# A change to a kernel

A Trainium2 kernel in raw Bass. Each change is traced through the code before it is run; then its result is given, and at the end why.

## The inputs

From the reference program:

~~~python
kernel_name = 'mk_adaln_d2_jaxref_r8_d8c63c'
~~~

The reference program's inputs, by name, type and shape:

~~~text
L0_attn_x: float32 [16, 256, 128]
L0_attn_Wattn: float32 [128, 384]
L0_attn_battn: float32 [384]
L0_attn_Wproj: float32 [128, 128]
L0_attn_bproj: float32 [128]
L0_attn_embk: float32 [128, 8]
L0_attn_embv: float32 [128, 8]
L0_ffn_gate_w: float32 [128, 8]
L0_ffn_c_fc: float32 [8, 128, 512]
L0_ffn_fc_bias: float32 [8, 1, 512]
L0_ffn_c_proj: float32 [8, 512, 128]
L0_ffn_proj_bias: float32 [8, 1, 128]
L0_c: float32 [16, 128]
L0_wmod: float32 [128, 768]
L1_attn_wq: float32 [128, 128]
L1_attn_bq: float32 [128]
L1_attn_wk: float32 [128, 128]
L1_attn_bk: float32 [128]
L1_attn_wv: float32 [128, 128]
L1_attn_bv: float32 [128]
L1_attn_wo: float32 [128, 128]
L1_attn_bo: float32 [128]
L1_attn_wi1: float32 [64, 128]
L1_attn_bi1: float32 [64]
L1_attn_wi2: float32 [1, 64]
L1_attn_bi2: float32 [1]
L1_ffn_Wr: float32 [128, 8]
L1_ffn_br: float32 [8]
L1_ffn_Wi: float32 [8, 128, 512]
L1_ffn_bi: float32 [8, 512]
L1_ffn_Wg: float32 [8, 128, 512]
L1_ffn_bg: float32 [8, 512]
L1_ffn_Wo: float32 [8, 512, 128]
L1_ffn_bo: float32 [8, 128]
L1_ffn_gamma: float32 [8, 128]
L1_ffn_beta: float32 [8, 128]
L1_c: float32 [16, 128]
L1_wmod: float32 [128, 768]
~~~

## The kernel

This version passes the check below. Parts that the changes do not touch are left out, as marked.

~~~python
from contextlib import ExitStack
import concourse.bass as bass
from concourse import mybir
ALU = mybir.AluOpType
ACT = mybir.ActivationFunctionType
AX = mybir.AxisListType
F32 = mybir.dt.float32
I32 = mybir.dt.int32
U32 = mybir.dt.uint32
BF16 = mybir.dt.bfloat16
P = 128
B, T, C, H = 16, 256, 128, 16
HD = C // H
NTOK = B * T
NT = NTOK // P
CH = 512
NCH = NTOK // CH
# ... lines 18 to 22 left out
TB = 8
TILES = T // TB
HALVES = 2 * B
E = 8
def view(ap, offset, dims):
    return bass.AP(ap.tensor, ap.offset + offset, [list(ap.ap[0])] + dims)
def wait(eng, sem, value):
    if isinstance(value, int) and value <= 0:
        return
    eng.wait_ge(sem, value)
def phase_semaphore(nc, k, name):
    sem = nc.alloc_semaphore(name)
    k.semaphores.append(sem)
    return sem
# ... lines 37 to 41 left out
class Chain:
    def __init__(self, eng, sem):
        self.eng, self.sem, self.n = eng, sem, 0
    def __call__(self, ins):
        self.n += 1
        ins.then_inc(self.sem, 1)
        self.eng.wait_ge(self.sem, self.n)
def norm_phase(nc, k, name, layer, which, beside, r=None):
    shift_i, scale_i = 3 * which, 3 * which + 1
    with ExitStack() as ctx:
        def sb(n, s, dt=F32):
            return ctx.enter_context(nc.sbuf_tensor(n + name, s, dt))
        def sem(n):
            return phase_semaphore(nc, k, n + name)
# ... lines 56 to 67 left out
        back, h_ready = sem("back"), sem("h_ready")
        block = ctx.enter_context(nc.Block())
# ... lines 70 to 174 left out
def spread(sp, a, b, paced=None):
# ... lines 176 to 192 left out
def open_phase(nc, d, k, a):
    with ExitStack() as ctx:
        def sb(n, s, dt=F32):
            return ctx.enter_context(nc.sbuf_tensor(n, s, dt))
        def sem(n):
            return phase_semaphore(nc, k, n)
# ... lines 199 to 218 left out
        x_in = [sem(f"x_in{i}") for i in range(NCH)]
        cond_in, w_in, emb_in, line_out, table_in = (sem(n) for n in ("cond_in", "w_in0", "emb_in", "line_out", "table_in"))
        wmod_in = [sem(f"wmod_in{l}") for l in range(2)]
        ident_ready, iota_ready = sem("ident_ready"), sem("iota_ready")
        pool_step, dve_step = sem("pool_step0"), sem("dve_step0")
# ... lines 224 to 226 left out
        rstd_ready, shift_ready, norm_done, back, h_ready = (sem(n) for n in ("rstd_ready0", "shift_ready0", "norm_done0", "back0", "h_ready0"))
# ... lines 228 to 232 left out
        block = ctx.enter_context(nc.Block())
        EARLY = 4
        @block.sync
        def _(sp):
# ... lines 237 to 266 left out
            for t in range(2 * TB):
                at = 2 * TB - 1 - t
# ... lines 269 to 281 left out
        def _(pool):
            step = Chain(pool, pool_step)
            step(pool.memset(k.ident[:, :], 0.0))
            pool.affine_select(out=k.ident[:, :], in_=k.ident[:, :], compare_op=ALU.not_equal, fill=1.0, base=0,
                               pattern=[[-1, P]], channel_multiplier=1).then_inc(ident_ready, 1)
# ... lines 287 to 290 left out
            pool.affine_select(out=flip[:, :], in_=flip[:, :], compare_op=ALU.not_equal, fill=1.0, base=1 - P,
                               pattern=[[1, P]], channel_multiplier=1).then_inc(flip_ready, 1)
# ... lines 293 to 295 left out
            def band(out, pattern, width):
                step(pool.affine_select(out=out, in_=out, compare_op=ALU.is_ge, fill=0.0, base=0,
                                        pattern=pattern, channel_multiplier=1))
                step(pool.affine_select(out=out, in_=out, compare_op=ALU.is_ge, fill=0.0, base=width - 1,
                                        pattern=[[-s, n] for s, n in pattern], channel_multiplier=-1))
# ... lines 301 to 308 left out
            for p in range(4):
                q = view(a.head_rows[QUADRANT * p:QUADRANT * (p + 1), 0, :], 0, [[HD, 4], [1, HD]])
                step(pool.affine_select(out=q, in_=q, compare_op=ALU.is_ge, fill=0.0, base=0,
                                        pattern=[[-TB, 4], [0, HD]], channel_multiplier=1))
                step(pool.affine_select(out=q, in_=q, compare_op=ALU.is_ge, fill=0.0, base=TB - 1,
                                        pattern=[[TB, 4], [0, HD]], channel_multiplier=-1))
            step(pool.memset(a.own_query[:, :, :], 0.0))
            for p in range(4):
                for h in range(4):
                    q = a.own_query[QUADRANT * p:QUADRANT * (p + 1), p, :]
                    step(pool.affine_select(out=q, in_=q, compare_op=ALU.not_equal, fill=1.0, base=-TB * h,
                                            pattern=[[-1, TB]], channel_multiplier=1))
            step(pool.memset(a.query_ones[:, :, :, :], 0.0))
            for p in range(4):
                q = a.query_ones[QUADRANT * p:QUADRANT * (p + 1), :, :, :]
                step(pool.affine_select(out=q, in_=q, compare_op=ALU.not_equal, fill=1.0, base=0,
                                        pattern=[[-TB, 4], [0, 4], [-1, TB]], channel_multiplier=1))
# ... lines 326 to 328 left out
            step(pool.affine_select(out=own, in_=own, compare_op=ALU.is_ge, fill=0.0, base=-3 * HD,
                                    pattern=[[-4 * HD, 4], [HD, 4]], channel_multiplier=1))
            step(pool.affine_select(out=own, in_=own, compare_op=ALU.is_ge, fill=0.0, base=4 * HD - 1,
                                    pattern=[[4 * HD, 4], [-HD, 4]], channel_multiplier=-1))
            step(pool.memset(a.fold[:, :, :], 0.0))
            m = view(a.fold[:, 0, :], 0, [[5 * HD, 4], [1, HD]])
            for r in range(P // HD):
                step(pool.affine_select(out=m, in_=m, compare_op=ALU.not_equal, fill=1.0, base=-HD * r,
                                        pattern=[[0, 4], [-1, HD]], channel_multiplier=1))
# ... lines 338 to 352 left out
        def _(pe):
            def rows_in(n):
# ... lines 355 to 545 left out
def rel_attention_phase(nc, k, a):
    with ExitStack() as ctx:
        def sb(n, s, dt=F32):
            return ctx.enter_context(nc.sbuf_tensor(n, s, dt))
        def sem(n):
            return phase_semaphore(nc, k, n)
# ... lines 552 to 568 left out
        inv_copied, y_ready, projd, gated, added = (sem(n) for n in ("inv_copied", "y_ready", "projd", "gated", "added"))
        summed, inv_ready, inv_spread, inv_turned = (sem(n) for n in ("summed", "inv_ready", "inv_spread", "inv_turned"))
        folded = sem("folded")
        block = ctx.enter_context(nc.Block())
        PAIRS = NP * B
        STEPS = PAIRS + NP + 1
        def exists(m):
            return 0 <= m < PAIRS
# ... lines 577 to 604 left out
        def _(sp):
            for b in range(2, B):
                if b % 2 == 0:
                    sp.wait_ge(a.q_out[b // 2], 16)
                sp.wait_ge(a.rel_ready, b - 1)
                spread(sp, a, b, score)
# ... lines 611 to 658 left out
        def _(pe):
            def scores(m):
# ... lines 661 to 674 left out
                for s in range(2):
                    for hp in range(2):
                        for i in range(4):
                            for z in range(2):
                                tile = 4 * (2 * j + s) + i
                                near = slice(max(0, TB * tile - NREL), TB * (tile + 1))
                                at = T + TB * z - TB * tile
# ... lines 682 to 782 left out
        def _(dve):
# ... lines 784 to 798 left out
            def normalize(b):
# ... lines 800 to 803 left out
                dve.tensor_tensor(y_T[:, b % 2, :], ps_y[:, 0, :], inv_y[:, :], ALU.mult).then_inc(y_ready, 1)
# ... lines 805 to 818 left out
        def _(act):
# ... lines 820 to 836 left out
            def gate(b):
                act.wait_ge(projd, b + 1)
                wait(act, added, b - 1)
                act.activation(upd[:, b % 2, :], ps_y[:, 0, :], ACT.Identity, scale=k.mod[:, 0, 2, b:b + 1],
                               bias=a.gate_bias[:, b:b + 1]).then_inc(gated, 1)
# ... lines 842 to 854 left out
KEPT = max(1, int(T * 0.3))
def sparse_loads(sp, d, a):
    def column(name, n):
        return d[name].rearrange("(p o) -> p o", o=1)[0:n, :]
    for i, name in enumerate(("wq", "wk", "wv", "wo")):
        sp.dma_start(a.w_rows[:, i, :], d["L1_attn_" + name]).then_inc(a.w_in, 16)
    sp.dma_start(a.wi1_rows[:, :], d["L1_attn_wi1"]).then_inc(a.w_in, 16)
    sp.dma_start(a.bq[:, :], column("L1_attn_bq", P), allow_slow_non_contiguous=True).then_inc(a.w_in, 16)
    sp.dma_start(a.bo[:, :], column("L1_attn_bo", P), allow_slow_non_contiguous=True).then_inc(a.w_in, 16)
    sp.dma_start(a.bi1[:, :], column("L1_attn_bi1", C // 2), allow_slow_non_contiguous=True).then_inc(a.w_in, 16)
    sp.dma_start(a.wi2[:, :], d["L1_attn_wi2"].rearrange("o p -> p o"), allow_slow_non_contiguous=True).then_inc(a.w_in, 16)
    sp.dma_start(a.bi2[:, :], bass.AP(d["L1_attn_bi2"].tensor, 0, [[0, P], [1, 1]]),
                 allow_slow_non_contiguous=True).then_inc(a.w_in, 16)
    for i, name in enumerate(("bk", "bv")):
        sp.dma_start(a.bkv[:, i * C:(i + 1) * C],
# ... lines 870 to 875 stand in the diff
            return ctx.enter_context(nc.sbuf_tensor(n, s, dt))
        def sem(n):
            return phase_semaphore(nc, k, n)
# ... lines 879 to 885 stand in the diff
        stats = sb("stats1", [P, NT, 6])
        moments = sb("moments1", [P, NT, 2])
        std, rstd, shift = sb("std1", [P, NT]), sb("rstd1", [P, NT]), sb("shift1", [P, NT])
        normed = sb("normed1", [P, 2, CH])
# ... lines 890 to 892 left out
        imp_col = sb("imp_col", [P, NT])
# ... lines 894 to 897 left out
        ps_q = ctx.enter_context(nc.psum_tensor("ps_q1", [P, CH], F32))
        ps_kv = ctx.enter_context(nc.psum_tensor("ps_kv1", [P, CH], F32))
        ps_i = ctx.enter_context(nc.psum_tensor("ps_i1", [P, CH], F32))
        ps_col = ctx.enter_context(nc.psum_tensor("ps_col1", [P, CH], F32))
# ... lines 902 to 909 stand in the diff
        block = ctx.enter_context(nc.Block())
# ... lines 911 to 935 stand in the diff
                pe.wait_ge(both_ready, 4 * (n + 1))
                wait(pe, added, n)
                for j in range(4):
                    m = pe.transpose(ps_c[:, j * P:(j + 1) * P], both[:, n % 2, j, :], k.ident[:, :])
# ... lines 940 to 947 left out
            def to_columns(n):
                pe.wait_ge(norm_done, n + 1)
                wait(pe, h_ready, n)
                for j in range(4):
                    m = pe.transpose(ps_out[:, j * P:(j + 1) * P], normed[:, n % 2, j * P:(j + 1) * P], k.ident[:, :])
                m.then_inc(back, 1)
            def hidden(n):
                pe.wait_ge(h_ready, n + 1)
# ... lines 956 to 978 left out
            pe.transpose(ps_kv[:, 0:C // 2], a.wi1_rows[:, :], k.ident[0:C // 2, 0:C // 2]).then_inc(w_turned, 1)
            for i in range(STEPS):
                if i == 3:
                    pe.wait_ge(w_copied, 3)
                    pe.wait_ge(wi2_ready, 1)
# ... lines 984 to 996 left out
                    combine(i)
                if chunk(i - 3):
                    keys_values(i - 3, 1)
# ... lines 1000 to 1006 stand in the diff
                    act.activation(part[:, n % 3, j, :], got[:, 0, t, :], ACT.Copy, scale=r.weight[:, t:t + 1]).then_inc(part_ready, 1)
            def deviation(n):
                act.wait_ge(var_ready, n + 1)
                act.activation(std[:, 4 * n:4 * n + 4], moments[:, 4 * n:4 * n + 4, 1], ACT.Sqrt,
                               bias=k.eps[:, 0:1]).then_inc(std_ready, 1)
            def normalize(n):
                act.wait_ge(shift_ready, n + 1)
                wait(act, back, n - 1)
# ... lines 1015 to 1019 left out
            def modulate(n):
                act.wait_ge(back, n + 1)
# ... lines 1022 to 1026 left out
                m.then_inc(h_ready, 1)
# ... lines 1028 to 1038 left out
            act.wait_ge(w_turned, 1)
            act.activation(w_T[:, :], ps_q[:, 0:3 * C], ACT.Copy).then_inc(w_copied, 1)
            act.activation(a.wo_T[:, :], ps_q[:, 3 * C:4 * C], ACT.Copy).then_inc(w_copied, 1)
            act.activation(wi1_T[:, :], ps_kv[:, 0:C // 2], ACT.Copy).then_inc(w_copied, 1)
# ... lines 1043 to 1059 left out
        def _(dve):
# ... lines 1061 to 1093 left out
                u = 2 * n + g
                dve.wait_ge(kv_ready, u + 1)
                dve.tensor_tensor(a.kv[:, 2 * u:2 * u + 2, :], ps_kv[:, :].rearrange("p (j c) -> p j c", j=2),
                                  view(a.bkv[:, :], 0, [[0, 2], [1, 2 * C]]), ALU.add).then_inc(kv_copied, 1)
# ... lines 1098 to 1104 stand in the diff
                dve.nop(nofuse=True)
                for j in range(4):
                    t = 4 * n + j
                    m = dve.scalar_tensor_tensor(out=compared[:, j, :], in0=imp_row[:, t // 2 * T:(t // 2 + 1) * T],
                                                 scalar=imp_col[:, t:t + 1], in1=before[:, t % 2, :],
                                                 op0=ALU.subtract, op1=ALU.is_gt, accum_out=a.rank[:, t:t + 1])
                m.then_inc(ranked, 1)
            dve.tensor_scalar(wi2_rep[:, :], k.ones[0:C // 2, :], a.wi2[:, 0:1], None, ALU.mult).then_inc(wi2_ready, 1)
            dve.tensor_scalar(a.gate_bias[:, :], k.mod[:, 1, 2, :], a.bo[:, 0:1], None, ALU.mult)
            dve.tensor_scalar(a.bq[:, :], a.bq[:, :], QK_SCALE, None, ALU.mult).then_inc(bq_ready, 1)
            dve.wait_ge(w_copied, 3)
# ... lines 1116 to 1135 left out
def flat_pieces():
    pieces = []
    for h in range(4):
        r = 0
        while r < KEPT:
            c, at = divmod(KEPT * h + r, P)
# ... lines 1142 to 1145 left out
def sparse_attention_phase(nc, k, a):
    with ExitStack() as ctx:
        def sb(n, s, dt=F32):
            return ctx.enter_context(nc.sbuf_tensor(n, s, dt))
        def sem(n):
            return phase_semaphore(nc, k, n)
# ... lines 1152 to 1169 left out
        y_done, inv_copied, y_ready, projd = (sem(n) for n in ("y_done1", "inv_copied1", "y_ready1", "projd1"))
        gated, added = sem("gated1"), sem("added1")
# ... lines 1172 to 1174 left out
        block = ctx.enter_context(nc.Block())
        k_at, v_at = 0, P
        ROUNDS = 2 * B
        def exists(m):
            return 0 <= m < ROUNDS
# ... lines 1180 to 1182 left out
        def _(sp):
            sp.wait_ge(values_clear, 1)
            for b in range(B):
                sp.wait_ge(v_ready, b + 1)
                wait(sp, gated, b - 2)
                for h, r, n, c, at in pieces:
                    sp.dma_start(view(v_flat[at:at + n, b % 3, c, :, :], HD * h, [[4 * HD, 4], [1, HD]]),
                                 view(v_rows[r:r + n, b % 2, :], HD * h, [[4 * HD, 4], [1, HD]])).then_inc(v_in[b % 2], 16)
# ... lines 1191 to 1363 left out
TOPK = 2
FF = 4 * C
FK = FF // P
CAPACITY = int(1.25 * NTOK * TOPK / E)
XS = 2 * P
MAXH = NTOK // P
SC = NTOK * TOPK // P + E - 1
PAIR_TILES = (SC - E) // 2
XTILES = PAIR_TILES + SC - 2 * PAIR_TILES
def halves(j):
    return 2 if j < PAIR_TILES else 1
def first_half(j):
    return 2 * min(j, PAIR_TILES) + max(j - PAIR_TILES, 0)
KT = TOPK * NT
def route_tables(nc, k, r, name, gate_w, gate_b, weights):
    r.w_in, r.const_ready, pool_step = (phase_semaphore(nc, k, n + name) for n in ("w_in", "const_ready", "pool_step"))
    r.rows_act, r.rows_dve, r.h_stored = (phase_semaphore(nc, k, n + name) for n in ("rows_act", "rows_dve", "h_stored"))
    r.tables_in, r.weights_in = phase_semaphore(nc, k, "tables_in" + name), phase_semaphore(nc, k, "weights_in" + name)
    r.loads = 16 if gate_b is None else 32
    def beside(block):
        @block.sync
        def _(sp):
            sp.dma_start(r.w[:, :], gate_w).then_inc(r.w_in, 16)
            if gate_b is not None:
                sp.dma_start(r.bias[:, :], bass.AP(gate_b.tensor, 0, [[0, P], [1, E]])).then_inc(r.w_in, 16)
            for f, (_, b) in enumerate(weights.fc):
                for g in range(FK):
                    sp.dma_start(r.fc_biases[:, :, f, g], b[:, g * P:(g + 1) * P].rearrange("e p -> p e"),
                                 allow_slow_non_contiguous=True).then_inc(r.tables_in, 16)
            for i, t in enumerate(weights.rows):
                sp.dma_start(r.out_rows[:, i, :, :], bass.AP(t.tensor, 0, [[0, P], [1, E * C]])).then_inc(r.tables_in, 16)
            for n in range(NCH):
                sp.wait_ge(r.rows_act, n + 1)
                sp.wait_ge(r.rows_dve, n + 1)
                sp.dma_start(k.h_dram.rearrange("(n p) c -> p n c", p=P)[:, 4 * n:4 * n + 4, :],
                             r.rows[:, 4 * n:4 * n + 4, 0:C]).then_inc(r.h_stored, 16)
        @block.gpsimd
        def _(pool):
            step = Chain(pool, pool_step)
            def count(out, pattern, base=0, channel_multiplier=0):
                step(pool.iota(out, pattern, base=base, channel_multiplier=channel_multiplier,
                               allow_small_or_imprecise_dtypes=True))
            step(pool.memset(r.later[:, :], 0.0))
            step(pool.affine_select(out=r.later[:, :], in_=r.later[:, :], compare_op=ALU.is_gt, fill=-1.0, base=0,
                                    pattern=[[1, P]], channel_multiplier=-1))
            count(r.prio[:, :], [[-1, E]], base=E)
            count(r.steps[:, :, :], [[0, E], [P, MAXH]])
            count(r.lane[:, :], [[1, P]])
            count(r.column[:, :], [[1, SC]])
            count(r.choice_id[:, :], [[P, KT]], base=1, channel_multiplier=1)
            count(r.slot_id[:, :], [[P, SC]], base=TOPK * NTOK + 1, channel_multiplier=1)
            count(r.tile_no[:, 0:PAIR_TILES, :], [[2, PAIR_TILES], [0, E]])
            count(r.tile_no[:, PAIR_TILES:XTILES, :], [[1, XTILES - PAIR_TILES], [0, E]], base=2 * PAIR_TILES)
            pool.sem_inc(r.const_ready, 1)
    return beside
GROUP = 8
def route_phase(nc, k, r, name, biased, capacity, weights):
    with ExitStack() as ctx:
        def sb(n, s, dt=F32):
            return ctx.enter_context(nc.sbuf_tensor(n + name, s, dt))
        def sem(n):
            return phase_semaphore(nc, k, n + name)
# ... lines 1426 to 1430 left out
        gap = sb("gap", [P, NT])
        upto = sb("upto", [P, KT, E])
        rank = sb("rank_e", [P, KT, E])
        ranked = sb("ranked_e", [P, KT, E])
        keep = sb("keep", [P, KT])
        need = sb("need", [P, E])
        pairs_i, odd_i = sb("pairs_i", [P, E], I32), sb("odd_i", [P, E], I32)
        pairs, odd = sb("pairs", [P, E]), sb("odd", [P, E])
        past, past_odd = sb("past", [P, E]), sb("past_odd", [P, E])
        bound, top_half = sb("bound", [P, E]), sb("top_half", [P, 1])
        start, last = sb("start", [P, E]), sb("last", [P, E])
        late = sb("late", [P, KT, E])
        past_all = sb("past_all", [P, XTILES])
# ... lines 1444 to 1450 stand in the diff
        column_hit = sb("column_hit", [P, 2 * GROUP, SC])
        owner_T = sb("owner_T", [SC, P])
        owner = sb("owner", [P, SC])
        token_f, second, free = sb("token_f", [P, SC]), sb("second", [P, SC]), sb("free", [P, SC])
# ... lines 1455 to 1462 left out
        block = ctx.enter_context(nc.Block())
        @block.sync
        def _(sp):
            if r.resident:
                for e in range(E):
                    for f, (w, _) in enumerate(weights.fc):
                        sp.dma_start(r.fc[:, e, f, :], w[e, :, :]).then_inc(r.weights_in, 16)
                    sp.dma_start(r.proj[:, e, :, :], weights.proj[e, :, :].rearrange("(f p) c -> p f c", p=P)).then_inc(r.weights_in, 16)
            sp.wait_ge(r.h_stored, 16 * NCH)
        @block.tensor
        def _(pe):
            pe.wait_ge(r.const_ready, 1)
            pe.wait_ge(hit_ready, 1)
            h = hit[:, :, :, :].rearrange("p c t e -> p (c t e)")
            pe.matmul(ps[:, 0, :], later[:, :], h, start=True, stop=False)
            pe.wait_ge(upto_ready, 1)
            pe.matmul(ps[:, 1, 0:E], k.ones[:, :], upto[:, KT - 1, :], start=True, stop=True).then_inc(total_ready, 1)
            pe.matmul(ps[:, 0, :], k.ones[:, :], upto[:, :, :].rearrange("p n e -> p (n e)"), start=False, stop=True).then_inc(rank_ready, 1)
            for n in range(KT):
                if n % GROUP == 0:
                    pe.wait_ge(lane_ready, n // GROUP + 1)
                pe.wait_ge(column_ready, n + 1)
                pe.matmul(ps[0:SC, 2, 0:P], column_hit[:, n % (2 * GROUP), :], lane_hit[:, n // GROUP % 2, n % GROUP, :],
                          start=n == 0, stop=n == KT - 1).then_inc(placed, 1)
            pe.wait_ge(owner_copied, 1)
            pe.transpose(ps[:, 0, 0:SC], owner_T[:, :], k.ident[0:SC, 0:SC]).then_inc(owner_turned, 1)
        @block.scalar
        def _(act):
            act.wait_ge(gap_ready, 1)
            act.activation(gap[:, :], gap[:, :], ACT.Exp).then_inc(exp_ready, 1)
            for n in range(KT):
                if n % GROUP == 0:
                    act.wait_ge(eq_ready, n // GROUP + 1)
                wait(act, placed, n - 2 * GROUP + 1)
                act.activation(column_hit[:, n % (2 * GROUP), :], column_eq[:, n // GROUP % 2, n % GROUP, :], ACT.Copy,
                               scale=choice_id[:, n:n + 1]).then_inc(column_ready, 1)
            act.wait_ge(placed, KT)
            act.activation(owner_T[:, :], ps[0:SC, 2, 0:P], ACT.Copy).then_inc(owner_copied, 1)
        @block.vector
        def _(dve):
# ... lines 1503 to 1507 left out
            dve.wait_ge(r.rows_act, NCH)
            dve.wait_ge(r.const_ready, 1)
            dve.wait_ge(r.w_in, r.loads)
# ... lines 1511 to 1564 left out
            for g in range(KT // GROUP):
                wait(dve, column_ready, GROUP * (g - 1))
                dve.tensor_tensor(column_eq[:, g % 2, :, :], view(column[:, :], 0, [[0, GROUP], [1, SC]]),
                                  view(part_f[:, 0, :], GROUP * g, [[1, GROUP], [0, SC]]), ALU.is_equal).then_inc(eq_ready, 1)
# ... lines 1569 to 1571 left out
            at = tile_no[:, :, :]
# ... lines 1573 to 1588 left out
            step(dve.tensor_scalar(r.token[:, :], token_f[:, :], 0.0, None, ALU.max))
            step(dve.scalar_tensor_tensor(out=free[:, :], in0=owner[:, :], scalar=0.0, in1=slot_id[:, :],
                                          op0=ALU.is_equal, op1=ALU.mult))
            step(dve.scalar_tensor_tensor(out=r.dest[:, :], in0=owner[:, :], scalar=-1.0, in1=free[:, :],
                                          op0=ALU.add, op1=ALU.add))
UNROLL = 4
ROWS = 8
LEAD = 2
def choice_rows(sp, k, r, n):
    for c in range(TOPK):
# ... lines 1599 to 1605 stand in the diff
    resident = r.resident
    with ExitStack() as ctx:
        def sb(n, s, dt=F32):
            return ctx.enter_context(nc.sbuf_tensor(n + name, s, dt))
        def sem(n):
            return phase_semaphore(nc, k, n + name)
        fc = sb("fc", [P, UNROLL, nf, FF])
        proj = sb("proj", [P, UNROLL, FK, C])
        fc_bias = sb("fc_bias", [P, UNROLL, nf * FK])
        fc_biases, out_rows, tables_in = r.fc_biases, r.out_rows, r.tables_in
        x_rows = sb("x_rows", [P, ROWS, 2, C])
# ... lines 1617 to 1632 left out
        halved, w_copied = sem("halved"), sem("w_copied")
        w_in = [sem(f"w_in{i}_") for i in range(UNROLL)]
        x_in = [sem(f"x_in{i}_") for i in range(ROWS)]
        x_turned, x_copied, fc_ready, act_ready = sem("x_turned"), sem("x_copied"), sem("fc_ready"), sem("act_ready")
        g_ready, out_ready, out_read, y_ready = sem("g_ready"), sem("out_ready"), sem("out_read"), sem("y_ready")
        stored = [sem(f"stored{i}_") for i in range(UNROLL)]
        block = ctx.enter_context(nc.Block())
        def exists(j):
            return 0 <= j < XTILES
        def count(j):
# ... lines 1643 to 1648 stand in the diff
                sp.wait_ge(halved, 1)
            else:
                sp.wait_ge(tables_in, 16 * (nf * FK + nr))
            for j in range(0 if resident else XTILES):
                s = j % UNROLL
                wait(sp, out_ready, j - UNROLL + 1)
                e = sp.value_load(r.expert[0:1, j:j + 1], min_val=0, max_val=E - 1)
                for f, (w, _) in enumerate(weights.fc):
                    sp.dma_start(fc[:, s, f, :], w[bass.ds(e, 1), :, :].rearrange("o p f -> (o p) f")).then_inc(w_in[s], 16)
                sp.dma_start(proj[:, s, :, :], weights.proj[bass.ds(e, 1), :, :].rearrange("o (f p) c -> p (o f) c", p=P)).then_inc(w_in[s], 16)
# ... lines 1659 to 1667 stand in the diff
            def first_layer(n):
                slot, w = n % UNROLL, P * halves(n)
                if resident:
                    pe.wait_ge(w_copied, n + 1)
                else:
                    pe.wait_ge(w_in[slot], 16 * nw * count(n))
                pe.wait_ge(x_copied, n + 1)
                for g in range(2):
                    for l in range(nf):
                        wait(pe, act_ready, 2 * nf * (n - 1) + g * nf + l + 1)
                        for f in (2 * g, 2 * g + 1):
                            m = pe.matmul(ps_h[:, l, g, f % 2, 0:w], fc[:, slot, l, f * P:(f + 1) * P], x_T[:, slot % 2, 0:w],
                                          start=True, stop=True)
                        m.then_inc(fc_ready, 1)
            def turn(n):
                slot = n % ROWS
                pe.wait_ge(x_in[slot], 16 * moved(n, ROWS))
# ... lines 1685 to 1688 left out
            def second_layer(j):
                s = j % UNROLL
                pe.wait_ge(g_ready if gated else act_ready, 2 * j + 2)
                wait(pe, out_read if gated else y_ready, j - 1)
# ... lines 1693 to 1705 left out
        def _(act):
            def copy_weights(n):
                s = n % UNROLL
                wait(act, out_ready, n - UNROLL + 1)
                wait(act, act_ready, 2 * nf * (n - UNROLL + 1))
# ... lines 1711 to 1713 left out
                act.activation(proj[:, s, :, :].rearrange("p f c -> p (f c)"), r.proj[:, bass.ds(e, 1), :, :].rearrange("p o f c -> p (o f c)"),
                               ACT.Copy).then_inc(w_copied, 1)
# ... lines 1716 to 1722 left out
            for n in range(-1, XTILES + 1):
                if exists(n):
                    if resident:
                        act.wait_ge(w_copied, n + 1)
                    slot, w = n % UNROLL, P * halves(n)
# ... lines 1728 to 1738 left out
                if exists(n):
                    act.wait_ge(x_turned, n + 1)
                    wait(act, fc_ready, 2 * nf * (n - 1))
                    act.activation(x_T[:, n % 2, 0:P * halves(n)], ps_x[:, 0:P * halves(n)], ACT.Copy).then_inc(x_copied, 1)
# ... lines 1743 to 1745 left out
        def _(dve):
            dve.wait_ge(tables_in, 16 * (nf * FK + nr))
            if gated:
                dve.tensor_scalar(fc_biases[:, :, 1, :], fc_biases[:, :, 1, :], 0.5, None, ALU.mult).then_inc(halved, 1)
            def gate(n, g):
                slot, w = n % 2, P * halves(n)
                dve.wait_ge(act_ready, 4 * n + 2 * g + 2)
                a1 = act1[:, slot, 2 * g:2 * g + 2, 0:w]
                dve.scalar_tensor_tensor(out=a1, in0=act2[:, slot, 2 * g:2 * g + 2, 0:w], scalar=1.0, in1=a1,
                                         op0=ALU.add, op1=ALU.mult).then_inc(g_ready, 1)
            def rows(j):
                e = dve.value_load(r.expert[0:1, bass.ds(j, 1)], min_val=0, max_val=E - 1)
                return [view(out_rows[:, i, bass.ds(e, 1), :], 0, [[1, C]]) for i in range(nr)]
# ... lines 1759 to 1765 stand in the diff
                out_b, = rows(j)
                dve.wait_ge(out_ready, j + 1)
                y_free(j)
                dve.tensor_tensor(y[:, s, 0:halves(j), :], ps_o[:, s % 2, 0:P * halves(j)].rearrange("p (h c) -> p h c", c=C),
                                  each(out_b, j), ALU.add).then_inc(y_ready, 1)
            def residual(j, out_b):
                s = j % UNROLL
                n = halves(j)
                c = cen[:, s % 2, 0:n, :]
                dve.wait_ge(out_ready, j + 1)
                dve.scalar_tensor_tensor(out=c, in0=ps_o[:, s % 2, 0:P * n].rearrange("p (h c) -> p h c", c=C), scalar=0.5,
                                         in1=x_rows[:, j % ROWS, 0:n, :], op0=ALU.mult, op1=ALU.add).then_inc(out_read, 1)
# ... lines 1778 to 1789 left out
            def normalize(j, gamma, beta):
# ... lines 1791 to 1801 left out
                m.then_inc(y_ready, 1)
# ... lines 1803 to 1818 left out
        def _(pool):
# ... lines 1820 to 1822 left out
            def gather(j):
                slot = j % ROWS
                for h in range(halves(j)):
                    c = first_half(j) + h
                    pool.indirect_dma_start(out=x_rows[:, slot, h, :], out_offset=None, in_=k.h_dram,
                                            in_offset=bass.IndirectOffsetOnAxis(ap=r.token[:, c:c + 1], axis=0)).then_inc(x_in[slot], 16)
            def scatter(j):
                slot = j % UNROLL
                pool.wait_ge(y_ready, j + 1)
                pool.nop(nofuse=True)
                for h in range(halves(j)):
                    c = first_half(j) + h
                    pool.indirect_dma_start(out=k.y_dram, out_offset=bass.IndirectOffsetOnAxis(ap=r.dest[:, c:c + 1], axis=0),
                                            in_=y[:, slot, h, :], in_offset=None).then_inc(stored[slot], 16)
# ... lines 1837 to 1844 stand in the diff
                if exists(j + ROWS):
# ... lines 1846 to 1857 stand in the diff
            return ctx.enter_context(nc.sbuf_tensor(n, s, dt))
        def sem(n):
            return phase_semaphore(nc, k, n)
        got, rows_in = r.got, r.rows_in
        part = sb("part_f", [P, 3, 4, C])
        both = sb("both_f", [P, 2, 4, C])
        rows = sb("rows_f", [P, NCH, CH])
# ... lines 1865 to 1867 left out
        turned, copied, stored = sem("turned_f"), sem("copied_f"), sem("stored_f")
        block = ctx.enter_context(nc.Block())
# ... lines 1870 to 1872 left out
        def _(pe):
            def combine(n):
                pe.wait_ge(both_ready, 4 * (n + 1))
                wait(pe, added, n - 1)
                for j in range(4):
                    m = pe.transpose(ps_c[:, n % 2, j * P:(j + 1) * P], both[:, n % 2, j, :], k.ident[:, :])
                m.then_inc(combined, 1)
            def to_rows(n):
                pe.wait_ge(added, n + 1)
                wait(pe, copied, n - 1)
                for j in range(4):
                    t = 4 * n + j
                    m = pe.transpose(ps_r[:, n % 2, j * P:(j + 1) * P], k.xT[:, t * P:(t + 1) * P], k.ident[:, :])
                m.then_inc(turned, 1)
            for i in range(NCH + 1):
                if chunk(i):
                    combine(i)
                if chunk(i - 1):
                    to_rows(i - 1)
        @block.scalar
        def _(act):
            def weigh(n):
                act.wait_ge(rows_in[n], 16 * TOPK)
                wait(act, both_ready, 4 * (n - 2))
                for j in range(4):
                    t = 4 * n + j
                    act.activation(part[:, n % 3, j, :], got[:, 0, t, :], ACT.Copy, scale=r.weight[:, t:t + 1]).then_inc(part_ready, 1)
            for i in range(NCH + 2):
                if chunk(i):
                    weigh(i)
                if chunk(i - 2):
                    act.wait_ge(turned, i - 1)
                    act.activation(rows[:, i - 2, :], ps_r[:, i % 2, :], ACT.Copy).then_inc(copied, 1)
        @block.vector
        def _(dve):
            def weigh(n):
                wait(dve, combined, n - 1)
                for j in range(4):
                    t = 4 * n + j
                    dve.wait_ge(part_ready, t + 1)
                    dve.scalar_tensor_tensor(out=both[:, n % 2, j, :], in0=got[:, 1, t, :], scalar=r.weight[:, NT + t:NT + t + 1],
                                             in1=part[:, n % 3, j, :], op0=ALU.mult, op1=ALU.add).then_inc(both_ready, 1)
            def add(n):
                dve.wait_ge(combined, n + 1)
                for s in range(2):
                    b = 2 * n + s
                    xs = k.xT[:, b * T:(b + 1) * T]
                    m = dve.scalar_tensor_tensor(out=xs, in0=ps_c[:, n % 2, s * T:(s + 1) * T], scalar=k.mod[:, 1, 5, b:b + 1],
                                                 in1=xs, op0=ALU.mult, op1=ALU.add)
                m.then_inc(added, 1)
            for i in range(NCH + 1):
                if chunk(i):
                    weigh(i)
                if chunk(i - 1):
                    add(i - 1)
        @block.sync
        def _(sp):
            for n in range(LEAD, NCH):
                choice_rows(sp, k, r, n)
            out = d["out"].rearrange("(n p) c -> p n c", p=P)
            for n in range(NCH):
# ... lines 1934 to 1946 stand in the diff
        r.fc_biases, r.out_rows = sb("fc_biases", [P, E, len(weights.fc), FK]), sb("out_rows", [P, len(weights.rows), E, C])
        with ExitStack() as early:
            def tb(n, s):
                return early.enter_context(nc.sbuf_tensor(n + name, s, F32))
            k.hT = tb("hT", [P, NTOK])
            r.w, r.bias, r.prio, r.later = tb("gate_w", [P, E]), tb("gate_b", [P, E]), tb("prio", [P, E]), tb("earlier", [P, P])
            r.steps, r.tile_no = tb("steps", [P, E, MAXH]), tb("tile_no", [P, XTILES, E])
            r.lane, r.column = tb("lane", [P, P]), tb("column", [P, SC])
            r.choice_id = tb("choice_id", [P, KT])
            r.slot_id = tb("slot_id", [P, SC])
            r.rows = tb("h_rows", [P, NT, C + E])
            norm_phase(nc, k, "_n" + name, layer, 1, route_tables(nc, k, r, name, gate_w, gate_b, weights), r)
# ... lines 1959 to 1972 stand in the diff
            return ctx.enter_context(nc.sbuf_tensor(n, s, dt))
        a = Place()
        a.qT, a.kv = sb("qT1", [P, NTOK]), sb("kv1", [P, NT, 2 * C])
        a.wo_T, a.bo, a.gate_bias = sb("wo_T", [P, C]), sb("bo1", [P, 1]), sb("gate_bias1", [P, B])
        a.rank, a.places = sb("rank", [P, NT]), sb("places", [P, KEPT])
        a.head_mask = sb("head_mask1", [P, 4])
        with ExitStack() as early:
            def tb(n, s):
                return early.enter_context(nc.sbuf_tensor(n, s, F32))
            a.w_rows = tb("w_rows1", [P, 4, C])
# ... lines 1983 to 1994 stand in the diff
    w = Place()
    w.fc = [(d["L1_ffn_Wi"], d["L1_ffn_bi"]), (d["L1_ffn_Wg"], d["L1_ffn_bg"])]
    w.proj = d["L1_ffn_Wo"]
# ... lines 1998 to 2004 stand in the diff
    with ExitStack() as ctx:
        def sb(n, s, dt=F32):
            return ctx.enter_context(nc.sbuf_tensor(n, s, dt))
# ... lines 2008 to 2013 left out
        k.y_dram = nc.dram_tensor("y_dram", (TOPK * NTOK + SC * P, C), F32, kind="Internal").ap()
# ... lines 2015 to 2017 left out
def layer0_attention(nc, d, k):
    with ExitStack() as ctx:
        def sb(n, s, dt=F32):
            return ctx.enter_context(nc.sbuf_tensor(n, s, dt))
# ... lines 2022 to 2027 left out
        a.head_mask, a.t_mask = sb("head_mask", [P, 4]), sb("t_mask", [P, TB])
# ... lines 2029 to 2036 left out
        a.spread_in = [phase_semaphore(nc, k, f"spread_in{i}") for i in range(2)]
        a.diag_ready, a.rel_ready = phase_semaphore(nc, k, "diag_ready"), phase_semaphore(nc, k, "rel_ready")
        with ExitStack() as early:
            def tb(n, s):
                return early.enter_context(nc.sbuf_tensor(n, s, F32))
# ... lines 2042 to 2067 left out
~~~

## The check

Each version is built for the chip and then run in the instruction-level simulator with its race detector on. The run must end, and the outputs must be finite and agree with the reference within bounds. A version can fail by a data race, a semaphore race, a deadlock, NaN or inf, wrong values, a read of memory that it has not written, or a refusal by the build. The simulator fills memory that was never written with NaN and refuses most reads of bytes that still belong to an earlier tile.

## Change 1, to the kernel above

~~~diff
--- before.py
+++ after.py
@@ -870,6 +870,21 @@
                      bass.AP(d["L1_attn_" + name].tensor, 0, [[0, P], [1, C]])).then_inc(a.w_in, 16)
     sp.wait_ge(a.w_in, 16 * 12)
 TINY = 2.0 ** -126
+def middle_constants(pool, a):
+    step = Chain(pool, a.pool_step)
+    before = a.before
+    step(pool.memset(before[:, :, :], -TINY))
+    step(pool.affine_select(out=before[:, :, :], in_=before[:, :, :], compare_op=ALU.is_gt, fill=0.0, base=0,
+                            pattern=[[P, 2], [-1, T]], channel_multiplier=1))
+    step(pool.memset(a.head_mask[:, :], 1.0))
+    for p in range(4):
+        m = a.head_mask[4 * HD * p:4 * HD * (p + 1), :]
+        step(pool.affine_select(out=m, in_=m, compare_op=ALU.is_ge, fill=0.0, base=0,
+                                pattern=[[-HD, 4]], channel_multiplier=1))
+        step(pool.affine_select(out=m, in_=m, compare_op=ALU.is_ge, fill=0.0, base=HD - 1,
+                                pattern=[[HD, 4]], channel_multiplier=-1))
+    pool.iota(a.places[:, :], [[1, KEPT]], base=0, channel_multiplier=0,
+              allow_small_or_imprecise_dtypes=True).then_inc(a.const_ready, 1)
 def middle_phase(nc, k, r, a):
     with ExitStack() as ctx:
         def sb(n, s, dt=F32):
@@ -879,7 +894,7 @@
         w_T = sb("w_T1", [P, 3 * C])
         wi1_T = sb("wi1_T", [P, C // 2])
         wi2_rep = sb("wi2_rep", [C // 2, P])
-        before = sb("before", [P, 2, T])
+        before = a.before
         got, rows_in = r.got, r.rows_in
         part = sb("part", [P, 3, 4, C])
         both = sb("both", [P, 2, 4, C])
@@ -902,8 +917,8 @@
         part_ready, both_ready, combined, added = sem("part_ready"), sem("both_ready"), sem("combined"), sem("added0")
         turned, stats_ready, var_ready, std_ready = sem("turned_m"), sem("stats_ready_m"), sem("var_ready_m"), sem("std_ready_m")
         rstd_ready, shift_ready, norm_done = sem("rstd_ready_m"), sem("shift_ready_m"), sem("norm_done_m")
-        back, h_ready, const_ready = sem("back_m"), sem("h_ready_m"), sem("const_ready_m")
-        w_turned, w_copied, wi2_ready, pool_step = sem("w_turned1"), sem("w_copied1"), sem("wi2_ready"), sem("pool_step_m")
+        back, h_ready = sem("back_m"), sem("h_ready_m")
+        w_turned, w_copied, wi2_ready = sem("w_turned1"), sem("w_copied1"), sem("wi2_ready")
         q_ready, kv_ready, hid_ready, imp_ready = sem("q_ready1"), sem("kv_ready1"), sem("hid_ready1"), sem("imp_ready1")
         q_copied, kv_copied, hid_copied, imp_copied = sem("q_copied1"), sem("kv_copied1"), sem("hid_copied1"), sem("imp_copied1")
         col_turned, col_ready, ranked, bq_ready = sem("col_turned"), sem("col_ready"), sem("ranked"), sem("bq_ready")
@@ -911,25 +926,10 @@
         STEPS = NCH + 5
         def chunk(n):
             return 0 <= n < NCH
-        @block.sync
-        def _(sp):
-            for n in range(LEAD, NCH):
-                choice_rows(sp, k, r, n)
         @block.gpsimd
         def _(pool):
-            step = Chain(pool, pool_step)
-            step(pool.memset(before[:, :, :], -TINY))
-            step(pool.affine_select(out=before[:, :, :], in_=before[:, :, :], compare_op=ALU.is_gt, fill=0.0, base=0,
-                                    pattern=[[P, 2], [-1, T]], channel_multiplier=1))
-            step(pool.memset(a.head_mask[:, :], 1.0))
-            for p in range(4):
-                m = a.head_mask[4 * HD * p:4 * HD * (p + 1), :]
-                step(pool.affine_select(out=m, in_=m, compare_op=ALU.is_ge, fill=0.0, base=0,
-                                        pattern=[[-HD, 4]], channel_multiplier=1))
-                step(pool.affine_select(out=m, in_=m, compare_op=ALU.is_ge, fill=0.0, base=HD - 1,
-                                        pattern=[[HD, 4]], channel_multiplier=-1))
-            pool.iota(a.places[:, :], [[1, KEPT]], base=0, channel_multiplier=0,
-                      allow_small_or_imprecise_dtypes=True).then_inc(const_ready, 1)
+            for n in range(LEAD, NCH):
+                slot_rows(pool, k, r, n)
         @block.tensor
         def _(pe):
             def combine(n):
@@ -1000,7 +1000,7 @@
         @block.scalar
         def _(act):
             def weigh(n):
-                act.wait_ge(rows_in[n], 16 * TOPK)
+                act.wait_ge(rows_in[n], 16 * TOPK * 4)
                 wait(act, both_ready, 4 * (n - 2))
                 for j in range(4):
                     t = 4 * n + j
@@ -1098,7 +1098,7 @@
             def rank(n):
                 dve.wait_ge(col_turned, n + 1)
                 if n == 0:
-                    dve.wait_ge(const_ready, 1)
+                    dve.wait_ge(a.const_ready, 1)
                 dve.tensor_copy(imp_col[:, 4 * n:4 * n + 4], ps_col[:, 0:4]).then_inc(col_ready, 1)
                 dve.wait_ge(col_ready, n + 1)
                 wait(dve, ranked, n)
@@ -1444,7 +1444,7 @@
         more = sb("more", [P, E, MAXH])
         slot = sb("slot_f", [P, KT])
         tile_e = sb("tile_e", [P, XTILES])
-        slot_i, part_i = sb("slot_i", [P, KT], I32), sb("part_i", [P, 2, KT], I32)
+        slot_i, part_i = r.slot, sb("part_i", [P, 2, KT], I32)
         part_f = sb("part_f", [P, 2, KT])
         lane_hit = sb("lane_hit", [P, 2, GROUP, P])
         column_eq = sb("column_eq", [P, 2, GROUP, SC])
@@ -1599,7 +1599,13 @@
         first = c * NT + 4 * n
         sp.dma_start(r.got[:, c, 4 * n:4 * n + 4, :],
                      k.y_dram.rearrange("(n p) c -> p n c", p=P)[:, first:first + 4, :]).then_inc(r.rows_in[n], 16)
-def expert_phase(nc, k, r, name, weights, gated, ahead):
+def slot_rows(pool, k, r, n):
+    for c in range(TOPK):
+        for t in range(4 * n, 4 * n + 4):
+            pool.indirect_dma_start(out=r.got[:, c, t, :], out_offset=None, in_=k.y_dram,
+                                    in_offset=bass.IndirectOffsetOnAxis(ap=r.slot[:, c * NT + t:c * NT + t + 1], axis=0)
+                                    ).then_inc(r.rows_in[n], 16)
+def expert_phase(nc, k, r, name, weights, gated, ahead, constants):
     nf = len(weights.fc)
     nr = len(weights.rows)
     nw = nf + 2
@@ -1643,6 +1649,8 @@
             return j // UNROLL + 1
         def moved(j, ring=UNROLL):
             return sum(halves(i) for i in range(j % ring, j + 1, ring)) if j >= 0 else 0
+        def written(j):
+            return moved(j) if gated else count(j)
         @block.sync
         def _(sp):
             if gated:
@@ -1659,9 +1667,15 @@
                 sp.dma_start(fc_bias[:, s, :], fc_biases[:, bass.ds(e, 1), :, :]).then_inc(w_in[s], 16)
             if ahead:
                 ahead(sp)
+            if not gated:
+                for j in range(XTILES):
+                    at = P * first_half(j)
+                    sp.wait_ge(y_ready, j + 1)
+                    sp.dma_start(k.y_dram[at:at + P * halves(j), :].rearrange("(h p) c -> p h c", p=P),
+                                 y[:, j % UNROLL, 0:halves(j), :]).then_inc(stored[j % UNROLL], 16)
             for i in range(UNROLL):
-                sp.wait_ge(stored[i], 16 * moved(XTILES - 1 - (XTILES - 1 - i) % UNROLL))
-            for n in range(LEAD):
+                sp.wait_ge(stored[i], 16 * written(XTILES - 1 - (XTILES - 1 - i) % UNROLL))
+            for n in range(LEAD if gated else 0):
                 choice_rows(sp, k, r, n)
         @block.tensor
         def _(pe):
@@ -1759,7 +1773,7 @@
             def each(row, j):
                 return view(row, 0, [[0, halves(j)], [1, C]])
             def y_free(j):
-                wait(dve, stored[j % UNROLL], 16 * moved(j - UNROLL))
+                wait(dve, stored[j % UNROLL], 16 * written(j - UNROLL))
                 dve.nop(nofuse=True)
             def finish(j):
                 s = j % UNROLL
@@ -1837,8 +1851,6 @@
             for j in range(ROWS):
                 gather(j)
             for j in range(XTILES + 1):
-                if not gated and exists(j - 1):
-                    scatter(j - 1)
                 if gated and exists(j):
                     pool.wait_ge(var_ready, j + 1)
                     pool.tensor_tensor(inv_std[:, j % 2, 0:halves(j)], moments[:, j % 2, 0:halves(j), 1], exponent[:, 0:halves(j)], ALU.pow).then_inc(inv_ready, 1)
@@ -1846,12 +1858,20 @@
                     if gated:
                         pool.wait_ge(out_read, j + 1)
                         pool.nop(nofuse=True)
-                    elif j == 0:
+                    else:
                         pool.wait_ge(x_turned, j + 1)
                         pool.nop(nofuse=True)
                     gather(j + ROWS)
                 if gated and exists(j - 1):
                     scatter(j - 1)
+            if constants:
+                constants(pool)
+            if not gated:
+                for i in range(UNROLL):
+                    pool.wait_ge(stored[i], 16 * written(XTILES - 1 - (XTILES - 1 - i) % UNROLL))
+                pool.nop(nofuse=True)
+                for n in range(LEAD):
+                    slot_rows(pool, k, r, n)
 def final_phase(nc, d, k, r):
     with ExitStack() as ctx:
         def sb(n, s, dt=F32):
@@ -1934,13 +1954,13 @@
                 sp.wait_ge(copied, n + 1)
                 sp.dma_start(out[:, 4 * n:4 * n + 4, :], rows[:, n, :].rearrange("p (j c) -> p j c", j=4)).then_inc(stored, 16)
             sp.wait_ge(stored, 16 * NCH)
-def experts(nc, d, k, name, layer, gate_w, gate_b, capacity, weights, gated, ahead, then):
+def experts(nc, d, k, name, layer, gate_w, gate_b, capacity, weights, gated, ahead, constants, then):
     with ExitStack() as ctx:
         def sb(n, s, dt=F32):
             return ctx.enter_context(nc.sbuf_tensor(n + name, s, dt))
         r = Place()
         r.weight, r.expert = sb("weight", [P, KT]), sb("expert", [P, XTILES], I32)
-        r.token, r.dest = sb("token", [P, SC], I32), sb("dest", [P, SC], I32)
+        r.token, r.dest, r.slot = sb("token", [P, SC], I32), sb("dest", [P, SC], I32), sb("slot_i", [P, KT], I32)
         r.resident = True
         if r.resident:
             r.fc, r.proj = sb("fc_all", [P, E, len(weights.fc), FF]), sb("proj_all", [P, E, FK, C])
@@ -1959,14 +1979,14 @@
             route_phase(nc, k, r, name, gate_b is not None, capacity, weights)
         r.got = sb("got", [P, TOPK, NT, C])
         r.rows_in = [phase_semaphore(nc, k, f"rows_in{n}_" + name) for n in range(NCH)]
-        expert_phase(nc, k, r, "_x" + name, weights, gated, ahead)
+        expert_phase(nc, k, r, "_x" + name, weights, gated, ahead, constants)
         then(r)
-def layer0_experts(nc, d, k, ahead, then):
+def layer0_experts(nc, d, k, ahead, constants, then):
     w = Place()
     w.fc = [(d["L0_ffn_c_fc"], d["L0_ffn_fc_bias"].rearrange("e o f -> (e o) f"))]
     w.proj = d["L0_ffn_c_proj"]
     w.rows = [d["L0_ffn_proj_bias"]]
-    experts(nc, d, k, "_m0", 0, d["L0_ffn_gate_w"], None, CAPACITY, w, False, ahead, then)
+    experts(nc, d, k, "_m0", 0, d["L0_ffn_gate_w"], None, CAPACITY, w, False, ahead, constants, then)
 def layers_between(nc, d, k):
     with ExitStack() as ctx:
         def sb(n, s, dt=F32):
@@ -1983,12 +2003,15 @@
             a.wi1_rows, a.wi2, a.bi2 = tb("wi1_rows", [C // 2, C]), tb("wi2", [C // 2, 1]), tb("bi2", [P, 1])
             a.bq, a.bi1, a.bkv = tb("bq1", [P, 1]), tb("bi1", [C // 2, 1]), tb("bkv1", [P, 2 * C])
             clear_semaphores(nc, k)
-            a.w_in = phase_semaphore(nc, k, "w_in1")
+            a.w_in, a.const_ready, a.pool_step = (phase_semaphore(nc, k, n) for n in ("w_in1", "const_ready_m", "pool_step_m"))
+            a.before = tb("before", [P, 2, T])
             def ahead(sp):
                 sparse_loads(sp, d, a)
             def then(r):
                 middle_phase(nc, k, r, a)
-            layer0_experts(nc, d, k, ahead, then)
+            def constants(pool):
+                middle_constants(pool, a)
+            layer0_experts(nc, d, k, ahead, constants, then)
             clear_semaphores(nc, k)
         sparse_attention_phase(nc, k, a)
 def layer1_experts(nc, d, k):
@@ -1998,7 +2021,7 @@
     w.rows = [d["L1_ffn_bo"], d["L1_ffn_gamma"], d["L1_ffn_beta"]]
     def then(r):
         final_phase(nc, d, k, r)
-    experts(nc, d, k, "_m1", 1, d["L1_ffn_Wr"], d["L1_ffn_br"], None, w, True, None, then)
+    experts(nc, d, k, "_m1", 1, d["L1_ffn_Wr"], d["L1_ffn_br"], None, w, True, None, None, then)
 class Place:
     pass
 def build(nc, d):
~~~

### Trace

1. Hunks in order:
- `middle_constants(pool, a)` is added. It fills `a.before`, `a.head_mask` and `a.places`, steps `a.pool_step` and raises `a.const_ready`.
- In `middle_phase`, `before` becomes `a.before`. Two local semaphores go, and the sync block of `choice_rows` goes. The gpsimd block now issues `slot_rows` for n = 2..7.
- The scalar wait becomes `16 * TOPK * 4`, and `rank` waits on `a.const_ready`.
- In `route_phase`, `slot_i` becomes `r.slot`.
- `slot_rows` is added, with 8 indirect gathers per n.
- `expert_phase` gains `constants` and `written`. For not gated, sync stores `y` linearly, and the final waits and `y_free` use `written`.
- The pool loop loses the ungated scatter and waits on `x_turned` for every j with `exists(j + ROWS)`. The constants, the stored waits and two `slot_rows` follow it.
- `experts`, `layer0_experts`, `layers_between` and `layer1_experts` pass the new argument and allocate `r.slot`, `a.before` and three semaphores.

2. Sizes. NTOK = 4096, NT = 32, KT = 64, SC = 64 + 7 = 71, PAIR_TILES = 31, XTILES = 31 + 9 = 40. `y_dram` has 8192 + 9088 = 17280 rows.

3. Does the linear store match the slot numbering? Tile j writes rows from `at = P * first_half(j)`, and "(h p) c -> p h c" puts `y[p, s, h]` at row 128*(first_half(j)+h)+p.
- j = 0: rows 0..255. j = 15: rows 3840..4095. j = 30: rows 7680..7935.
- j = 31: `first_half` = 62, rows 7936..8063. j = 39: `first_half` = 31*2+8 = 70, rows 8960..9087.
- All 9088 slot rows are written once, free slots included, because `r.token` is clamped with `ALU.max` at 0 and those tiles still compute.
- The gather for x uses column c = first_half(j)+h and lane p, so slot = 128c + p on both sides.

4. Does `r.slot` hold that number? `column` is `[[1, SC]]` with base 0 and `lane` is `[[1, P]]` with base 0. They are compared with parts of width KT, so a zero-based slot splits as column and lane. The conversion and the split into `part_i` stand in left-out lines. The I32 type and the [P, KT] shape are unchanged. The old return path wrote `y_dram` at `r.dest` = choice_id − 1 = 128n + p, and read row tile `c * NT + 4 * n`. The new index column `c * NT + t` names the same choice.

5. Could a choice over CAPACITY have a slot outside 0..9087? The old code read every choice row of an Internal DRAM tensor and multiplied it by its weight. A choice never placed would leave its row unwritten unless some unseen line filled it, and 0 × NaN is NaN. SC is also sized for all 8192 choices plus padding. This favours a dropped choice still being placed, with its weight cleared. The deciding line is left out, so a small risk stays.

6. `stored` counts. Ungated tiles now raise 16 once each, and `written(j)` = `j // UNROLL + 1`.
- `y_free(0)` gives written(−4) = 0, so it is skipped. `y_free(3)` gives written(−1) = 0, also skipped.
- `y_free(4)` waits 16 and `y_free(39)` waits 16*written(35) = 144, the nine stores of slot 3 before it.
- Final waits: i = 0 gives tile 36, i = 3 gives tile 39, each 160 = 10 stores.
- Two stores on one semaphore are never in flight together, since store j+4 needs `y_ready` j+5, which follows `y_free(j+4)`. The partial-count hazard of sharing a DMA semaphore does not arise.

7. Can sync deadlock? Its order is the `tables_in` wait, `ahead(sp)` with its wait of 16*12, then the stores. `resident` is True, so the weight loop is empty. The vector engine may stop at `y_free(4)` while sync sits in `ahead`, but those loads depend on no engine of this block. DVE only needs sync to reach store 0, which needs `y_ready` 1, already produced.

8. The removed scatter carried the wait on `y_ready`. Was that protecting `x_rows`? `gather(j + ROWS)` overwrites slot j % 8. The ungated reader is the PE transpose in `turn`, and the new branch waits `x_turned` j+1 for each j from 0 to 31. Ungated `finish` adds only `out_b`; `residual` reads `x_rows`, but gated keeps `out_read`. Likewise `x_in[slot]` is only raised again after PE has passed its previous wait, because `x_turned` follows that wait. This closes without `y_ready`.

9. Pool tail. Does `slot_rows` read `y_dram` before it lands? Pool waits all four `stored` at 160, then has the nop, then issues 16 gathers. The Trainium skill's DMA page says the full increment means the data has landed, so writes by sync queue DMAs are ordered before these reads. The remaining gathers in `middle_phase` follow the block boundary, before which sync and pool both waited.

10. `rows_in[n]`: 2 choices × 4 tiles × 16 = 128, and the scalar wait is 16*2*4 = 128. The vector `weigh` of the final phase reads `got[:, 1]` behind `part_ready`. In the middle phase that body is left out and untouched. Layer 1 still issues `choice_rows` for `LEAD if gated` and n = 2..7 in `final_phase`, with wait 32, and its scatter still raises per half, matched by `moved`.

11. `got` is allocated after `early` closes, so it may reuse `k.hT` or `r.rows`. `h_stored` is waited for at 16*8 by sync in `route_phase`, and the block ends before expert work. Is anything writing `y_dram` again while layer 0 gathers run? Layer 1 scatters come after the middle phase, whose scalar engine waited for every `rows_in[n]`.

12. Constants. `a.before` is allocated and the three semaphores are made after `clear_semaphores` in `layers_between`. The next printed clear comes after `layer0_experts`, so `const_ready` survives until `rank(0)`. The pool steps count from 0 on a fresh `a.pool_step`. Each affine_select waits for its predecessor, and `places` is a separate buffer whose iota raises `const_ready`. Names: "pool_step_m" and "const_ready_m" differ from "pool_step_m0" and "const_ready_m0", and "slot_i_m0" replaces the one formerly in the route phase. `a.before` is referenced by a closure called later than its assignment.

13. Legality. The gather has the form of the existing `h_dram` gather: [P, C] output, [P, 1] I32 offsets, issued by gpsimd. The linear store is fp32 to fp32 from SP, with a contiguous last dim. Outstanding pool gathers rise to 48 in the middle phase, 128 rows each. The skill names too many descriptors for the Pool carveout as a hang cause, but gives no count per issue that these would exceed.

14. Space. `before` adds 2 KiB through the expert and route phases and `r.slot` 256 bytes. The full total cannot be formed from the printed parts, but the expert phase likely comes to roughly 180 KiB against 208, so growth is small.

15. Weighing. No certain fault appears. The riskiest new access is the indirect read of `y_dram` by `r.slot`. Its ordering is closed by `pool.wait_ge(stored[i], 16 * written(...))`, and its coverage by all 9088 rows being stored. What remains is the unseen making of `slot_i` for dropped choices and the descriptor load on the pool queue. The forecast is that the version passes.

Verdict before the run: it passes the check (chance of passing: 85 in 100).

### Result

The version failed with a data race.

~~~text
RaceCondition: Serialization hazard (Pool instruction with Q7 core 2 reading SBUF partitions 32-47 then Pool instruction with Q7 core 0 reading SBUF partitions 32-47): the earlier instruction completes at semaphore $150 >= 144 and engine Pool has only waited for $150 >= 128 when the current instruction issues; two Q7 cores both reading, or both writing, the same 16 SBUF partitions at the same time can corrupt data and hang the Pool engine (seen on trn2 hardware). Make the Pool engine wait for the earlier instruction's completion before it issues the current one.
Earlier instruction:
I-14373 :  PL DMACopy out=[dt.float32@x_rows_x_m0_set:[[2048, 128], [1, 128]]] in=[dt.float32@h_dram_set:[[128, 4096], [1, 128]], dt.int32@token_m0_set+63:[[71, 128], [1, 1]], R[Pool_last_index_14371]] queue=qPoolDynamic mode=Copy oob_is_err=True cce_op=AluOpType.bypass single_packet=False ant_dge_precooked=False  update:S[x_in0__x_m0]+=16
Current instruction:
I-14419 :  PL TensorScalarAffineSelect wait:S[pool_step_m]>=5 out=[dt.float32@head_mask1_set+128:[[4, 32], [1, 4]]] in=[R[Pool_zero], dt.float32@head_mask1_set+128:[[4, 32], [1, 4]]] base=0 pattern=[[-8, 4]] channel_multiplier=1 compare_op=AluOpType.is_ge fill_value=nan  update:S[pool_step_m]++1
~~~

## Trying a fix

The message sets the earlier gather through `r.token` column 63, Q7 core 2 on partitions 32-47, against the current `affine_select` of `head_mask` in `middle_constants`, p = 1, whose cores count from partition 32, so core 0 takes them. Column 63 is tile 32, slot 0: tiles 0, 8, 16 and 24 give 8 increments of 16 and tile 32 the ninth, hence 144. The last loop wait, `x_turned` at 32, proves 128. The change's `constants(pool)` call brought these selects behind the unwaited gathers of tiles 32 to 39. Pool must know all eight slots complete before them. `x_turned` at XTILES does this, since each `turn` waits for its `x_in` count; placed before `constants`, it covers p = 2 and 3 too. The later `slot_rows` follow chained selects, and the middle phase's Pool block issues only gathers.

~~~diff
--- before.py
+++ after.py
@@ -1866,4 +1866,5 @@
                     scatter(j - 1)
             if constants:
+                pool.wait_ge(x_turned, XTILES)
                 constants(pool)
             if not gated:
~~~

Turn 39 follows the `x_in` waits of tiles 32 to 39, so `x_turned` at 40 proves every gather before the first partial select. The wait cannot deadlock on Pool: all gathers are issued, sync stores tiles independently, and no engine of this block needs the constants. No count or space changes. What remains is a second fault hidden behind this one, chiefly `slot_i` in left-out lines or the indirect reads of `y_dram`; this weighs moderately. Chance of passing: 85 in 100.

The patched version passed the check.

The run confirms that waiting for `x_turned` at XTILES closes the reported race and that no second fault shows; the patched version was not run on a chip. It cures the fault, since the order is real. That the increment follows the transposes rests on left-out lines of `turn`. It gives up the overlap of the constants with the last x gathers, and also holds them for the PE transposes, which is somewhat more order than the gathers need.

## Why change 1 failed

By the message, two Pool cores must not both read, or both write, the same 16 partitions at once; Pool must first wait for the earlier instruction. Before the change, the selects stood in `middle_phase`, a later block, behind Pool's own `scatter` waits on `y_ready`, which had proved every x gather complete. The hazard is real on trn2: by the message it can corrupt data and hang the Pool engine.

The trace in hindsight. Step 12 went wrong. "Each affine_select waits for its predecessor" covers only the `Chain` instructions. The indirect gathers still in flight on the same engine were not considered. Step 8 had the needed number, j from 0 to 31, but used it only to ask whether `x_rows` was free. It never asked which gathers Pool still had open when the loop ended, and it missed that the removed `scatter` had made Pool wait for `y_ready` up to 40. Step 15's "No certain fault appears" and its forecast of a pass were therefore wrong too.

The printed code shows it: `gather(j + ROWS)` at j = 31 issues tile 39, no wait stands between the loop and `constants(pool)`, and the `stored` waits come only after it.

Step 14's "roughly 180 KiB" is given without a sum. The tile ranges, `stored` counts and `rows_in` counts recount correctly.

To carry over. When Pool compute is moved behind indirect gathers issued by Pool, compute which gathers its waits prove complete. Then compare the start partitions: an operand starting elsewhere than partition 0 can put a different core on the same 16 partitions. The rule is not limited to gathers: it holds for any two Pool instructions in which two different cores both read, or both write, the same 16 partitions.
